# A change to a kernel

A Trainium2 kernel in Tile for eight cores. Each change is traced through the code before it is run; then its result is given, and at the end why.

## The inputs

From the reference program:

~~~python
kernel_name = 'mk_early_fusion_d1_tok_img256_r4_fdeaf4'
~~~

The reference program's inputs, by name, type and shape, before any split over the cores:

~~~text
x: bfloat16 [8, 64, 128, 64]
txt: bfloat16 [8, 32, 64]
L0_tok_W: bfloat16 [64, 1152]
L0_attn_w_qkv: bfloat16 [192, 64]
L0_attn_w_proj: bfloat16 [64, 64]
L0_attn_b_proj: bfloat16 [64]
L0_ffn_gate_w: bfloat16 [64, 8]
L0_ffn_gate_b: bfloat16 [8]
L0_ffn_W1: bfloat16 [8, 64, 128]
L0_ffn_b1: bfloat16 [8, 128]
L0_ffn_W2: bfloat16 [8, 128, 64]
L0_ffn_b2: bfloat16 [8, 64]
~~~

## The kernel

This version passes the check below.

~~~python
import numpy as np
import concourse.bass as bass
import concourse.tile as tile
from concourse import mybir
F32 = mybir.dt.float32
F16 = mybir.dt.float16
BF16 = mybir.dt.bfloat16
I32 = mybir.dt.int32
ALU = mybir.AluOpType
ACTF = mybir.ActivationFunctionType
AX = mybir.AxisListType
ENG = mybir.EngineType
SAFE = (74.0 / 64.0) ** 2
SHIFT = 0.125
def input_shard_spec():
    m = ("core_a", "core_b", "hbm")
    return {"x": (m, None, None, None), "txt": (m, None, None)}
def kernel(tc, ins, outs):
    nc = tc.nc
    x, txt = ins["x"], ins["txt"]
    out = outs[0]
    p = np.arange(16)[None, :]
    f = np.arange(9)[:, None]
    ang = 2 * np.pi * f * p / 16
    dft_np = np.concatenate([np.cos(ang) / 4, -np.sin(ang) / 4], 0).astype(np.float16)
    const_np = np.zeros((128, 324), np.float16)
    const_np[:, 0:128] = np.eye(128)
    const_np[0:64, 128:192] = const_np[0:64, 192:256] = np.eye(64) - 1.0 / 64
    const_np[64, 128:256] = 1.0 / (64 * SHIFT)
    const_np[0:64, 256:320] = np.kron(np.eye(4), np.ones((16, 16)))
    const_np[0:64, 320:324] = np.kron(np.eye(4), np.ones((16, 1)))
    c_dft = nc.inline_tensor(dft_np, name="c_dft")
    c_const = nc.inline_tensor(const_np, name="c_const")
    with (
        tc.sbuf_pool(name="const", bufs=1) as cp,
        tc.sbuf_pool(name="work", bufs=2) as wk,
        tc.sbuf_pool(name="pp", bufs=4) as ppool,
        tc.psum_pool(name="ps", bufs=2) as ps,
        tc.psum_pool(name="pm", bufs=3) as pm,
        tc.psum_pool(name="po", bufs=1) as po,
        tc.manual_schedule(engines={ENG.PE, ENG.Activation, ENG.DVE, ENG.SP}),
    ):
        eps = cp.tile([128, 1], F32, name="eps")
        nc.vector.memset(eps[:], 1e-5)
        warm = cp.tile([128, 1], F32, name="warm")
        nc.scalar.activation(warm[:], eps[:], ACTF.Sqrt)
        dft = cp.tile([18, 16], F16, name="dft")
        nc.sync.dma_start(out=dft[:], in_=c_dft[:, :])
        wf = cp.tile([18, 64, 64], BF16, name="wf")
        nc.sync.dma_start(out=wf[:], in_=ins["L0_tok_W"][:, :].rearrange("d (r c) -> r d c", r=18))
        wqkv = cp.tile([64, 3, 64], BF16, name="wqkv")
        tx = cp.tile([32, 64], BF16, name="tx")
        nc.gpsimd.dma_start(out=tx[:], in_=txt[0])
        xs = cp.tile([128, 17, 4, 64], BF16, name="xs")
        xv = x[0].rearrange("c (n h j) v -> h c n (j v)", n=16, h=2, j=4)
        xsf = xs[:].rearrange("p n j v -> p n (j v)")
        cst = cp.tile([128, 324], F16, name="cst")
        for lo, hi in ((0, 6), (6, 9), (9, 16)):
            if lo == 6:
                nc.sync.dma_start(out=cst[:], in_=c_const[:, :])
                nc.sync.dma_start(out=wqkv[:], in_=ins["L0_attn_w_qkv"][:, :].rearrange("(s r) c -> r s c", s=3))
            for h in range(2):
                nc.sync.dma_start(out=xsf[64 * h:64 * h + 64, lo:hi], in_=xv[h][:, lo:hi])
        ident = cst[:, 0:128]
        cen = cst[0:65, 128:256]
        hmask = cst[0:64, 256:320]
        hsel = cst[0:64, 320:324]
        w1r = cp.tile([65, 1032], BF16, name="w1r")
        nc.sync.dma_start(out=w1r[0:64, 0:1024].rearrange("k (e m) -> k e m", e=8), in_=ins["L0_ffn_W1"][:, :, :].rearrange("e k m -> k e m"))
        nc.sync.dma_start(out=w1r[64:65, 0:1024].rearrange("k (e m) -> k e m", e=8), in_=ins["L0_ffn_b1"][:, :].unsqueeze(0))
        nc.sync.dma_start(out=w1r[0:64, 1024:1032], in_=ins["L0_ffn_gate_w"][:, :])
        nc.sync.dma_start(out=w1r[64:65, 1024:1032], in_=ins["L0_ffn_gate_b"][:].unsqueeze(0))
        wpn = cp.tile([64, 64], BF16, name="wpn")
        nc.sync.dma_start(out=wpn[:], in_=ins["L0_attn_w_proj"][:, :])
        wpa = cp.tile([65, 64], BF16, name="wpa")
        nc.sync.dma_start(out=wpa[64:65, :], in_=ins["L0_attn_b_proj"][:].unsqueeze(0))
        w2 = cp.tile([128, 8, 64], BF16, name="w2")
        nc.sync.dma_start(out=w2[:], in_=ins["L0_ffn_W2"][:, :, :].rearrange("e k m -> k e m"))
        b2 = cp.tile([8, 64], BF16, name="b2")
        nc.sync.dma_start(out=b2[:], in_=ins["L0_ffn_b2"][:, :])
        wqT = cp.tile([64, 4, 32], BF16, name="wqT")
        wkT = cp.tile([64, 4, 32], BF16, name="wkT")
        nc.vector.memset(wqT[:], 0.0)
        nc.vector.memset(wkT[:], 0.0)
        vbd = cp.tile([128, 4, 17], F16, name="vbd")
        nc.vector.memset(vbd[:], 0.0)
        kbd = cp.tile([128, 4, 32], BF16, name="kbd")
        nc.vector.memset(kbd[:], 0.0)
        qbd = cp.tile([128, 4, 32], BF16, name="qbd")
        nc.vector.memset(qbd[:], 0.0)
        nmx = cp.tile([128, 1056], BF16, name="nmx")
        nc.vector.memset(nmx[:], 0.0)
        kone = cp.tile([128, 1], F32, name="kone")
        nc.vector.memset(kone[:], 0.0)
        for h in range(4):
            nc.vector.memset(kone[32 * h:32 * h + 1, :], 1.0)
        qm = cp.tile([128, 4, 1024], BF16, name="qm")
        nc.vector.memset(qm[:], 0.0)
        va = cp.tile([128, 8, 4, 17], F16, name="va")
        nc.gpsimd.memset(va[:, :, :, 16:17], 1.0)
        for h in range(4):
            nc.gpsimd.memset(vbd[32 * h:32 * h + 32, h, 16:17], 1.0)
        wvT = cp.tile([64, 64], BF16, name="wvT")
        for h in range(2):
            nc.gpsimd.tensor_copy(xs[64 * h:64 * h + 64, 16], xs[64:128, 15, 3:4, :].to_broadcast([64, 4, 64]))
        oT = cp.tile([65, 1056], F16, name="oT")
        identb = cp.tile([128, 128], BF16, name="identb")
        identf = cp.tile([128, 128], F32, name="identf")
        nc.gpsimd.tensor_copy(identf[:], ident)
        x2T = cp.tile([128, 1056], F16, name="x2T")
        w1c = cp.tile([128, 8, 128], F16, name="w1c")
        gwc = cp.tile([64, 8], F16, name="gwc")
        hnT = cp.tile([64, 1056], F16, name="hnT")
        q_sb = cp.tile([128, 1024], BF16, name="q_sb")
        k_sb = cp.tile([128, 1024], BF16, name="k_sb")
        h_sb = cp.tile([128, 9, 64], F32, name="h_sb")
        h1 = cp.tile([128, 9, 64], F32, name="h1")
        obs = {
            0: cp.tile([128, 5, 64], BF16, name="ob0"),
            1: cp.tile([128, 4, 64], BF16, name="ob1"),
        }
        wz = cp.tile([128, 512], BF16, name="wz")
        nc.gpsimd.memset(wz[:], 0.0)
        def warm_up(d, n):
            for _ in range(n):
                nc.tensor.matmul(d, lhsT=wz[:, 0:128], rhs=wz[:], start=True, stop=True)
        def keep_warm(n, tag):
            d = misc([128, 512], F32, "kw" + tag)
            warm_up(d[:], n)
        def misc(shape, dt, name):
            return pm.tile(shape, dt, tag="m", name=name)
        def wt_pool(shape, dt, name):
            return po.tile(shape, dt, tag="o", name=name)
        side = []
        def chain(*ops):
            for op in ops:
                op()
                if side:
                    side.pop(0)()
        def stats(src, n, tag, mv=None):
            P = src.shape[0]
            st = wk.tile([128, 4, 6], F32, name="st" + tag, tag="st")
            if mv is None:
                mv = wk.tile([128, 4, 2], F32, name="mv" + tag, tag="mv", bufs=4)
            chain(*[lambda i=i: nc.vector.bn_stats(st[:P, i, :], src[:, i, :]) for i in range(n)])
            chain(*[lambda i=i: nc.vector.bn_aggr(mv[:P, i, :], st[:P, i, :]) for i in range(n)])
            return mv
        def rstd_sqrt(mv, P, n, tag):
            v = wk.tile([128, 5], F32, name="v" + tag, tag="v")
            nc.scalar.activation(v[:P, :n], mv[:P, :n, 1], ACTF.Sqrt, bias=eps[:P])
            return v
        def rstd_recip(v, P, n, tag):
            y = wk.tile([128, 5], F32, name="y" + tag, tag="y", bufs=4)
            nc.vector.reciprocal(y[:P, :n], v[:P, :n])
            return y
        def rstd_act(mv, P, n, tag):
            return rstd_recip(rstd_sqrt(mv, P, n, tag), P, n, tag)
        def rstd_start(mv, P, n, tag):
            v = wk.tile([128, 5], F32, name="v" + tag, tag="v")
            y = wk.tile([128, 5], F32, name="y" + tag, tag="y", bufs=4)
            t = wk.tile([128, 5], F32, name="t" + tag, tag="t")
            ti = wk.tile([128, 5], I32, name="ti" + tag, tag="ti")
            chain(
                lambda: nc.vector.tensor_scalar(v[:P, :n], mv[:P, :n, 1], 1e-5, None, op0=ALU.add),
                lambda: nc.vector.tensor_scalar(ti[:P, :n], v[:P, :n].bitcast(I32), 1, None, op0=ALU.logical_shift_right),
                lambda: nc.vector.tensor_scalar(y[:P, :n].bitcast(I32), ti[:P, :n], -1.0, float(0x5F3759DF), op0=ALU.mult, op1=ALU.add),
            )
            if n == 2:
                nc.vector.tensor_scalar(v[:P, :n], v[:P, :n], -0.5, None, op0=ALU.mult)
            return y, v, t
        def rstd_step(yvt, P, n):
            y, v, t = yvt
            if n == 2:
                for i in range(2):
                    yi, vi = y[:P, i:i + 1], v[:P, i:i + 1]
                    nc.vector.scalar_tensor_tensor(t[:P, i:i + 1], yi, vi, yi, op0=ALU.mult, op1=ALU.mult)
                chain(
                    lambda: None,
                    lambda: nc.vector.scalar_tensor_tensor(y[:P, :n], t[:P, :n], 1.5, y[:P, :n], op0=ALU.add, op1=ALU.mult),
                )
                return
            chain(
                lambda: nc.vector.tensor_tensor(t[:P, :n], y[:P, :n], y[:P, :n], op=ALU.mult),
                lambda: nc.vector.scalar_tensor_tensor(t[:P, :n], t[:P, :n], -0.5, v[:P, :n], op0=ALU.mult, op1=ALU.mult),
                lambda: nc.vector.scalar_tensor_tensor(y[:P, :n], t[:P, :n], 1.5, y[:P, :n], op0=ALU.add, op1=ALU.mult),
            )
        def rstd_dve(mv, P, n, tag):
            yvt = rstd_start(mv, P, n, tag)
            rstd_step(yvt, P, n)
            rstd_step(yvt, P, n)
            return yvt[0]
        def apply(src, dst, mv, y, i0, n, pool_from=None):
            P = src.shape[0]
            for i in range(n):
                d, sr = dst[:, i], src[:, i, :]
                if len(d.shape) == 3:
                    sr = sr.unsqueeze(1).to_broadcast([P, 2, 64])
                eng = nc.gpsimd if pool_from is not None and i >= pool_from else nc.vector
                eng.tensor_scalar(d, sr, mv[:P, i0 + i, 0:1], y[:P, i0 + i:i0 + i + 1], op0=ALU.subtract, op1=ALU.mult)
        def transposes(src, n, tag, pool=None):
            P = src.shape[0]
            tp = (pool or misc)([64, 512], F16, "tp" + tag)
            for i in range(n):
                nc.tensor.transpose(tp[:, i * P:(i + 1) * P], src[:, i, :], ident[0:P, 0:P])
            return tp
        M = cp.tile([128, 2, 2, 2, 4, 16], F16, name="M")
        Mv = M[:].rearrange("p g t b j d -> p b j g d t")
        wd = cp.tile([64, 2, 64], BF16, name="wd")
        gr = wt_pool([64, 2, 64], F32, "gr")
        for g in range(2):
            mp = misc([128, 16, 16], F32, f"mp{g}")
            for dd in range(16):
                d = 32 * g + 2 * dd
                nc.tensor.matmul(mp[:, dd, :], lhsT=wf[:, d:d + 2, :].rearrange("r a c -> r (a c)"), rhs=dft[:], start=True, stop=True)
            if g == 1:
                nc.vector.tensor_copy(identb[:], ident)
                wt = ps.tile([64, 4, 64], BF16, tag="s", name="wt")
                for s in range(3):
                    nc.tensor.transpose(wt[:, s, :], wqkv[:, s, :], identb[0:64, 0:64])
            mpv = mp[:].rearrange("p d (b h j) -> p h b j d", b=2, h=2, j=4)
            for d2 in range(2):
                for h in range(2):
                    src = mpv[64 * d2:64 * d2 + 64, h]
                    dst = M[64 * h:64 * h + 64, g, d2]
                    if g == 0:
                        nc.vector.tensor_copy(dst, src)
                    else:
                        nc.scalar.copy(dst, src)
            if g == 1:
                nc.vector.tensor_scalar(wd[:, 0, :], wt[:, 0, :], 0.25, None, op0=ALU.mult)
                nc.vector.tensor_copy(wd[:, 1, :], wt[:, 1, :])
        nc.vector.tensor_scalar(wqT[:, :, 1:17], wt[:, 0, :].rearrange("p (h d) -> p h d", h=4), 0.25, None, op0=ALU.mult)
        nc.vector.tensor_copy(wkT[:, :, 1:17], wt[:, 1, :].rearrange("p (h d) -> p h d", h=4))
        wq2 = wqT[:].rearrange("p h d -> p (h d)")
        wk2 = wkT[:].rearrange("p h d -> p (h d)")
        nc.vector.tensor_copy(wvT[:], wt[:, 2, :])
        hself = cp.tile([64, 4], F32, name="hself")
        nc.gpsimd.tensor_copy(hself[:], hsel)
        nc.vector.tensor_copy(h_sb[0:32, 8, :], tx[:])
        mvt = stats(h_sb[0:32, 8:9, :], 1, "t")
        mv01 = wk.tile([128, 4, 2], F32, name="mvf01", tag="mv", bufs=4)
        hnt = wk.tile([32, 1, 64], F16, name="hnt", tag="hnt")
        def tokens(tiles, hp, t0=0):
            for t, i in enumerate(tiles, t0):
                k = 0
                for b in range(2):
                    for j in range(4):
                        for a in range(2):
                            n = 8 * (i // 4) + 4 * a + i % 4
                            nc.tensor.matmul(hp[64 * a:64 * a + 64, t, :], lhsT=xs[:, n + b, j, :], rhs=Mv[:, b, j], start=(k == 0), stop=(k == 7))
                        k += 1
        hpa = misc([128, 2, 64], F32, "hpa")
        tokens((0,), hpa)
        for i in range(2):
            nc.tensor.matmul(gr[:, i, :], lhsT=wd[:, i, :], rhs=wd[:, i, :], start=True, stop=True)
        gk = cp.tile([64, 64], F32, name="gk")
        nc.vector.tensor_tensor(gk[:], gr[:, 1, :], hmask, op=ALU.mult)
        nc.vector.tensor_tensor(gk[:], gr[:, 0, :], gk[:], op=ALU.mult)
        rs = cp.tile([64, 1], F32, name="rs")
        nc.vector.tensor_reduce(rs[:], gk[:], axis=AX.X, op=ALU.add)
        tokens((1,), hpa, 1)
        hpb = misc([128, 2, 64], F32, "hpb")
        tokens((2,), hpb)
        tokens((3,), hpb, 1)
        fs = wt_pool([1, 4], F32, "fs")
        nc.tensor.matmul(fs[:], lhsT=rs[:], rhs=hself[:], start=True, stop=True)
        tpk = ps.tile([128, 2, 512], F32, tag="s", name="tpk")
        kw = tpk[:, 1, :]
        warm_up(kw, 1)
        hp23 = wt_pool([128, 4, 64], F32, "hp23")
        tokens(range(4, 8), hp23)
        stats(hpa[:], 2, "f0", mv01[:, 0:2])
        yt = rstd_act(mvt, 32, 1, "t")
        fm = cp.tile([1, 1], F32, name="fm")
        nc.vector.tensor_reduce(fm[:], fs[:], axis=AX.X, op=ALU.max)
        flag = cp.tile([1, 1], I32, name="flag")
        nc.vector.tensor_scalar(flag[:], fm[:], SAFE, None, op0=ALU.is_gt)
        stats(hpb[:], 2, "f1", mv01[:, 2:4])
        vt01 = rstd_sqrt(mv01, 128, 4, "f01")
        nc.scalar.activation(warm[:], eps[:], ACTF.Exp)
        apply(h_sb[0:32, 8:9, :], hnt[:], mvt, yt, 0, 1)
        y01 = rstd_recip(vt01, 128, 4, "f01")
        hn01 = wk.tile([128, 4, 64], F16, name="hn01", tag="hn")
        apply(hpa[:], hn01[:, 0:2, :], mv01, y01, 0, 2)
        apply(hpb[:], hn01[:, 2:4, :], mv01, y01, 2, 2)
        mv23 = stats(hp23[:], 4, "f23")
        def front_T(c, hn):
            tp = transposes(hn, 2, f"f{c}")
            nc.vector.tensor_copy(hnT[:, 256 * c:256 * c + 256], tp[:, 0:256])
        def front_qk(c):
            cols = slice(256 * c, 256 * c + 256)
            kp = misc([128, 256], F32, f"kp{c}")
            qp = ps.tile([128, 256], F32, tag="s", name="qp0") if c == 0 else misc([128, 256], F32, f"qp{c}")
            nc.tensor.matmul(kp[:], lhsT=wk2, rhs=hnT[:, cols], start=True, stop=True)
            nc.tensor.matmul(qp[:], lhsT=wq2, rhs=hnT[:, cols], start=True, stop=True)
            return kp, qp
        def front_k(c, kq):
            cols = slice(256 * c, 256 * c + 256)
            if c == 0:
                nc.scalar.activation(k_sb[:, cols], kq[0][:], ACTF.Identity, bias=kone[:])
            else:
                nc.vector.tensor_scalar(k_sb[:, cols], kq[0][:], kone[:], None, op0=ALU.add)
        def front_q(c, kq):
            cols = slice(256 * c, 256 * c + 256)
            if c == 0:
                nc.vector.tensor_copy(q_sb[:, cols], kq[1][:])
            else:
                nc.vector.tensor_tensor(q_sb[:, cols], kq[1][:], nmx[:, cols], op=ALU.add)
            eng = nc.vector if c < 2 else nc.gpsimd
            for h in range(4):
                r = slice(32 * h, 32 * h + 32)
                eng.tensor_copy(qm[r, h, cols], q_sb[r, cols])
        tpx = [ps.tile([64, 512], F16, tag="s", name="tpx0")[:], tpk[0:64, 0, :].bitcast(F16)]
        for t in range(4):
            if t % 2 == 0:
                warm_up(kw, 1)
            if t == 2:
                unsafe = nc.values_load(flag[0:1, 0:1], engines=(ENG.PE, ENG.DVE), min_val=0, max_val=1)
            nc.tensor.transpose(tpx[t // 2][:, 128 * (t % 2):128 * (t % 2) + 128], hn01[:, t, :], ident)
        nc.tensor.transpose(tpx[1][:, 256:288], hnt[:, 0, :], ident[0:32, 0:32])
        nc.scalar.copy(hnT[:, 0:256], tpx[0][:, 0:256])
        kq0 = front_qk(0)
        front_k(0, kq0)
        front_q(0, kq0)
        nc.vector.tensor_copy(hnT[:, 256:512], tpx[1][:, 0:256])
        nc.vector.tensor_copy(hnT[:, 1024:1056], tpx[1][:, 256:288])
        nc.scalar.copy(h_sb[:, 0:2, :], hpa[:])
        nc.scalar.copy(h_sb[:, 2:4, :], hpb[:])
        nc.scalar.copy(h_sb[:, 4:8, :], hp23[:])
        def row_maxima():
            def sm(shape, dt, name):
                return ps.tile(shape, dt, tag="s", name=name)
            hnB = cp.tile([64, 1056], F16, name="hnB")
            qB = cp.tile([128, 1056], BF16, name="qB")
            kB = cp.tile([128, 1056], BF16, name="kB")
            hb = cp.tile([128, 4, 64], F16, name="hbB")
            for c in range(2):
                hc = h_sb[:, 4 * c:4 * c + 4, :]
                mv = stats(hc, 4, f"B{c}")
                y = rstd_dve(mv, 128, 4, f"B{c}")
                apply(hc, hb[:], mv, y, 0, 4)
                tp = transposes(hb[:], 4, f"B{c}", sm)
                nc.vector.tensor_copy(hnB[:, 512 * c:512 * c + 512], tp[:])
            nc.vector.tensor_copy(hnB[:, 1024:1056], hnT[:, 1024:1056])
            for lo in (0, 352, 704):
                qk = ps.tile([128, 2, 512], F32, tag="s", name=f"qkB{lo}")
                nc.tensor.matmul(qk[:, 0, 0:352], lhsT=wq2, rhs=hnB[:, lo:lo + 352], start=True, stop=True)
                nc.tensor.matmul(qk[:, 1, 0:352], lhsT=wk2, rhs=hnB[:, lo:lo + 352], start=True, stop=True)
                nc.vector.tensor_copy(qB[:, lo:lo + 352], qk[:, 0, 0:352])
                nc.vector.tensor_copy(kB[:, lo:lo + 352], qk[:, 1, 0:352])
            nm = cp.tile([128, 4, 32], BF16, name="nmB")
            nc.vector.memset(nm[:], 0.0)
            ma = cp.tile([128, 2], F32, name="maB")
            for t in range(9):
                P = 32 if t == 8 else 128
                for h in range(4):
                    r = slice(32 * h, 32 * h + 32)
                    lq = qB[r, 128 * t:128 * t + P]
                    s = ps.tile([128, 2, 512], F32, tag="s", name=f"sB{t}_{h}")
                    for j in range(2):
                        nc.tensor.matmul(s[0:P, j, :], lhsT=lq, rhs=kB[r, 512 * j:512 * j + 512], start=True, stop=True)
                    s2 = sm([128, 32], F32, f"sxB{t}_{h}")
                    nc.tensor.matmul(s2[0:P], lhsT=lq, rhs=kB[r, 1024:1056], start=True, stop=True)
                    nc.vector.tensor_reduce(ma[0:P, 0:1], s[0:P].rearrange("p a b -> p (a b)"), axis=AX.X, op=ALU.max)
                    nc.vector.tensor_reduce(ma[0:P, 1:2], s2[0:P], axis=AX.X, op=ALU.max)
                    nc.vector.tensor_tensor(ma[0:P, 0:1], ma[0:P, 0:1], ma[0:P, 1:2], op=ALU.max)
                    nc.vector.tensor_scalar(nm[0:P, h, 0:1], ma[0:P, 0:1], -1.0, None, op0=ALU.mult)
                nt = sm([128, 128], BF16, f"ntB{t}")
                nc.tensor.transpose(nt[:, 0:P], nm[0:P].rearrange("p h d -> p (h d)"), identb[0:P, 0:P])
                nc.vector.tensor_copy(nmx[:, 128 * t:128 * t + P], nt[:, 0:P])
            for h in range(4):
                nc.vector.tensor_copy(qm[32 * h:32 * h + 1, h, 0:256], nmx[32 * h:32 * h + 1, 0:256])
                nc.vector.tensor_copy(q_sb[32 * h:32 * h + 1, 0:256], nmx[32 * h:32 * h + 1, 0:256])
        with tc.If(unsafe > 0, preferred_fallthrough_block=False):
            row_maxima()
        yvt23 = rstd_start(mv23, 128, 4, "f23")
        rstd_step(yvt23, 128, 4)
        nc.gpsimd.memset(oT[64:65, :], 1.0)
        nc.gpsimd.memset(obs[0][:, 4, :], 0.0)
        def front_v(c):
            vp = misc([128, 2, 64], F32, f"vp{c}")
            for t in range(2):
                nc.tensor.matmul(vp[:, t, :], lhsT=hnT[:, 256 * c + 128 * t:256 * c + 128 * t + 128], rhs=wvT[:], start=True, stop=True)
            nc.vector.tensor_copy(va[:, 2 * c:2 * c + 2, :, 0:16], vp[:].rearrange("p t (h d) -> p t h d", h=4))
        kbd2 = kbd[:].rearrange("p h d -> p (h d)")
        qbd2 = qbd[:].rearrange("p h d -> p (h d)")
        def front_text():
            qk_t = misc([128, 128], F32, "qk_t")
            tcols = hnT[:, 1024:1056]
            nc.tensor.matmul(qk_t[:, 0:32], lhsT=wq2, rhs=tcols, start=True, stop=True)
            nc.tensor.matmul(qk_t[:, 32:64], lhsT=wk2, rhs=tcols, start=True, stop=True)
            for h in range(4):
                r = slice(32 * h, 32 * h + 32)
                nc.tensor.matmul(qk_t[r, 64:80], lhsT=tcols, rhs=wvT[:, 16 * h:16 * h + 16], start=True, stop=True)
            for h in range(4):
                r = slice(32 * h, 32 * h + 32)
                nc.vector.tensor_tensor(qbd[r, h, :], qk_t[r, 0:32], nmx[r, 1024:1056], op=ALU.add)
                nc.vector.tensor_scalar(kbd[r, h, :], qk_t[r, 32:64], kone[r], None, op0=ALU.add)
                nc.vector.tensor_copy(vbd[r, h, 0:16], qk_t[r, 64:80])
        def gen_front23():
            rstd_step(yvt23, 128, 4)
            hn = wk.tile([128, 4, 64], F16, name="hn23", tag="hn")
            apply(h_sb[:, 4:8, :], hn[:], mv23, yvt23[0], 0, 4)
            yield 2
            for c in (2, 3):
                front_T(c, hn[:, 2 * c - 4:2 * c - 2, :])
                yield 1
                kq = front_qk(c)
                front_k(c, kq)
                front_q(c, kq)
                yield 1
                front_v(c)
                yield 1
            front_text()
            yield 1
            wp = misc([64, 64], BF16, "wp")
            nc.tensor.transpose(wp[:], wpn[:], identb[0:64, 0:64])
            nc.vector.tensor_copy(wpa[0:64, :], wp[:])
            yield 1
            for j in range(2):
                we = misc([128, 512], F32, f"we{j}")
                nc.tensor.matmul(we[:], lhsT=cen, rhs=w1r[:, 512 * j:512 * j + 512], start=True, stop=True)
                nc.vector.tensor_copy(w1c[:, 4 * j:4 * j + 4, :].rearrange("p e m -> p (e m)"), we[:])
                yield 1
            wg = misc([128, 8], F32, "wg")
            nc.tensor.matmul(wg[:], lhsT=cen, rhs=w1r[:, 1024:1032], start=True, stop=True)
            nc.vector.tensor_copy(gwc[:], wg[0:64, :])
        T0 = {0: 0, 2: 4, 3: 6, 1: 8}
        NT = {0: 4, 2: 2, 3: 2, 1: 1}
        COL = {0: 0, 2: 512, 3: 768, 1: 1024}
        o_ps = {}
        started = set()
        def av(c, idx, lhsT, rhs):
            if c not in o_ps:
                o_ps[c] = misc([128, 1, 4, 17], F32, "o1") if c == 1 else po.tile([128, 4, 4, 17], F32, tag="o", name=f"o{c}")
            nc.tensor.matmul(o_ps[c][idx], lhsT=lhsT, rhs=rhs, start=c not in started, stop=False, skip_group_check=True)
            started.add(c)
        PACKED = {(0, 0, 3, 1), (0, 0, 5, 0), (2, 4, 0, 1), (2, 4, 4, 0), (3, 6, 2, 0)}
        class Unit:
            def __init__(self, c, qt, nq, kts, hp):
                self.a = (c, qt, nq, kts, hp)
            def S(self):
                c, qt, nq, kts, hp = self.a
                w = 128 * nq
                self.s = ps.tile([128, 2, 512], F32, tag="s", name=f"s{c}_{qt}_{kts[0]}_{hp}")
                for ki, kt in enumerate(kts):
                    for j in range(2):
                        h, keys, cols = 2 * hp + j, slice(128 * kt, 128 * kt + 128), slice(128 * qt, 128 * qt + w)
                        if (c, qt, kts[0], hp) in PACKED:
                            r = slice(32 * h, 32 * h + 32)
                            lhsT, rhs = k_sb[r, keys], q_sb[r, cols]
                        else:
                            lhsT, rhs = k_sb[:, keys], qm[:, h, cols]
                        nc.tensor.matmul(self.s[:, j, w * ki:w * ki + w], lhsT=lhsT, rhs=rhs, start=True, stop=True)
            def E(self):
                c, qt, nq, kts, hp = self.a
                self.p = ppool.tile([128, 2, 512], BF16, tag="pt", name=f"p{c}_{qt}_{kts[0]}_{hp}")
                nc.scalar.activation(self.p[:], self.s[:], ACTF.Exp)
            def AV(self):
                c, qt, nq, kts, hp = self.a
                w = 128 * nq
                for j in range(2):
                    h = 2 * hp + j
                    for ki, kt in enumerate(kts):
                        for t in range(nq):
                            av(c, np.s_[:, qt + t - T0[c], h, :], self.p[:, j, w * ki + 128 * t:w * ki + 128 * t + 128], va[:, kt, h, :])
        class TextKeys:
            def __init__(self, c):
                self.c = c
            def S(self):
                c = self.c
                w = 128 * NT[c]
                self.s = misc([128, 512], F32, f"sx{c}")
                nc.tensor.matmul(self.s[:, 0:w], lhsT=kbd2, rhs=q_sb[:, COL[c]:COL[c] + w], start=True, stop=True)
            def E(self):
                w = 128 * NT[self.c]
                self.p = ppool.tile([128, 512], BF16, tag="pt", name=f"px{self.c}")
                nc.scalar.activation(self.p[:, 0:w], self.s[:, 0:w], ACTF.Exp)
            def AV(self):
                for t in range(NT[self.c]):
                    av(self.c, np.s_[:, t, :, :], self.p[:, 128 * t:128 * t + 128], vbd[:])
        class TextQueries:
            def S(self):
                self.s = ps.tile([128, 8, 128], F32, tag="s", name="st")
                for kt in range(8):
                    nc.tensor.matmul(self.s[:, kt, :], lhsT=k_sb[:, 128 * kt:128 * kt + 128], rhs=qbd2, start=True, stop=True)
                self.s2 = misc([128, 128], F32, "stt")
                nc.tensor.matmul(self.s2[:], lhsT=kbd2, rhs=qbd2, start=True, stop=True)
            def E(self):
                self.p = ppool.tile([128, 8, 128], BF16, tag="pt", name="ptx")
                nc.scalar.activation(self.p[:], self.s[:], ACTF.Exp)
                self.p2 = ppool.tile([128, 128], BF16, tag="ptt", name="ptt", bufs=1)
                nc.scalar.activation(self.p2[:], self.s2[:], ACTF.Exp)
            def AV(self, heads=(0,)):
                for h in heads:
                    for kt in range(8):
                        av(1, np.s_[0:32, 0, h, :], self.p[:, kt, 32 * h:32 * h + 32], va[:, kt, h, :])
                    av(1, np.s_[0:32, 0, h, :], self.p2[:, 32 * h:32 * h + 32], vbd[:, h, :])
        cws, cwTs, cwBs = {}, {}, {}
        mvs = {k: cp.tile([128, n, 2], F32, name=f"mv_{k}") for k, n in ((0, 5), (2, 2), (3, 2))}
        zs = {k: cp.tile([128, n, 8], F32, name=f"z_{k}") for k, n in ((0, 5), (2, 2), (3, 2))}
        mks = {k: cp.tile([128, n, 8], F32, name=f"mk_{k}") for k, n in ((0, 5), (2, 2), (3, 2))}
        nc.gpsimd.memset(mvs[0][:], 1.0)
        nc.gpsimd.memset(zs[0][:], 0.0)
        nc.gpsimd.memset(mks[0][:], 0.0)
        WAIT = {0: (2, 1, 2, 1, 1, 2, 1, 2, 3), 2: (2, 1, 1, 1, 2, 1, 1, 1, 1), 3: (1,) * 9}
        cw_dram = {(c, t): nc.dram_tensor(f"cw_dram{c}_{t}", [8, w], F16) for c, t, w in ((1, 0, 32), (0, 0, 128), (0, 2, 128))}
        def post_head(on, mv, h1c, parts):
            for c, n, P, i0 in parts:
                rc = wk.tile([128, 16], F32, name=f"rc{c}", tag="rc")
                ov = o_ps[c][0:P, 0:n].rearrange("p t h d -> p (t h) d")
                nc.vector.reciprocal(rc[0:P, 0:4 * n], ov[:, :, 16])
                nc.vector.tensor_tensor(
                    on[0:P, i0:i0 + n].rearrange("p t (h d) -> p (t h) d", h=4), ov[:, :, 0:16],
                    rc[0:P, 0:4 * n].unsqueeze(2).to_broadcast([P, 4 * n, 16]), op=ALU.mult)
            yield
            for c, n, P, i0 in parts:
                tp = transposes(on[0:P, i0:i0 + n], n, f"o{c}")
                nc.vector.tensor_copy(oT[0:64, COL[c]:COL[c] + n * P], tp[:, 0:n * P])
            yield
            for c, n, P, i0 in parts:
                pj = misc([128, 4, 64], F32, f"pj{c}")
                for t in range(n):
                    nc.tensor.matmul(pj[0:P, t, :], lhsT=oT[:, COL[c] + P * t:COL[c] + P * t + P], rhs=wpa[:], start=True, stop=True)
                h1c[c] = h1[0:P, T0[c]:T0[c] + n, :]
                chain(lambda: nc.vector.tensor_tensor(h1c[c], pj[0:P, 0:n, :], h_sb[0:P, T0[c]:T0[c] + n, :], op=ALU.add))
                stats(h1c[c], n, f"p{c}", mv[0:P, i0:i0 + n])
            yield
        def post_text():
            on = wk.tile([128, 5, 64], F16, name="ont", tag="on")
            for _ in post_head(on, mvs[0], {}, [(1, 1, 32, 4)]):
                yield 1
        def post(k):
            parts = [(0, 4, 128, 0), (1, 1, 32, 4)] if k == 0 else [(k, 2, 128, 0)]
            N = 5 if k == 0 else 2
            W = WAIT[k]
            mv, z, mk = mvs[k], zs[k], mks[k]
            h1c, xns, gs = {}, {}, {}
            on = wk.tile([128, 5, 64], F16, name=f"on{k}", tag="on")
            head = post_head(on, mv, h1c, parts[:1])
            for n in range(3):
                next(head)
                yield W[n]
            if k == 0:
                h1c[1] = h1[0:32, 8:9, :]
            yvt = rstd_start(mv, 128, N, f"p{k}")
            rstd_step(yvt, 128, N)
            yield W[3]
            rstd_step(yvt, 128, N)
            y = yvt[0]
            yield W[4]
            for c, n, P, i0 in parts:
                xns[c] = wk.tile([128, n, 2, 64], F16, name=f"xn{c}", tag=f"xn{n}")
                apply(h1c[c], xns[c][0:P], mv, y, i0, n, {1: 0}.get(c))
            yield W[5]
            for c, n, P, i0 in parts:
                col = COL[c]
                tx2 = misc([128, 512], F16, f"tx{c}")
                for i in range(n):
                    nc.tensor.transpose(tx2[:, i * P:(i + 1) * P], xns[c][0:P, i].rearrange("p a d -> p (a d)"), ident[0:P, 0:P])
                nc.vector.tensor_scalar(x2T[:, col:col + n * P], tx2[:, 0:n * P], SHIFT, None, op0=ALU.add)
            yield W[6]
            for c, n, P, i0 in parts:
                g = misc([128, 4, 8], F32, f"g{c}")
                for t in range(n):
                    nc.tensor.matmul(g[0:P, t, :], lhsT=x2T[0:64, COL[c] + P * t:COL[c] + P * t + P], rhs=gwc[:], start=True, stop=True)
                m8 = wk.tile([128, 4, 8], F32, name=f"m8{c}", tag="m8")
                for t in range(n):
                    nc.vector.max(m8[0:P, t, :], g[0:P, t, :])
                nc.vector.tensor_tensor(z[0:P, i0:i0 + n], g[0:P, 0:n], m8[0:P, 0:n, 0:1].to_broadcast([P, n, 8]), op=ALU.subtract)
                nc.vector.tensor_tensor(mk[0:P, i0:i0 + n], g[0:P, 0:n], m8[0:P, 0:n, 1:2].to_broadcast([P, n, 8]), op=ALU.is_ge)
            yield W[7]
            th = wk.tile([128, 5, 8], F32, name=f"th{k}", tag="th")[:, 0:N]
            nc.scalar.activation(th, z[:], ACTF.Tanh, scale=0.5)
            dn = wk.tile([128, 5, 8], F32, name=f"dn{k}", tag="dn")[:, 0:N]
            sm = wk.tile([128, 5], F32, name=f"sm{k}", tag="sm")[:, 0:N]
            cw = cp.tile([128, N, 8], F16, name=f"cw{k}")
            ops = [
                lambda: nc.vector.tensor_scalar(dn, th, -1.0, 1.0, op0=ALU.mult, op1=ALU.add),
                lambda: nc.vector.reciprocal(dn, dn),
                lambda: nc.vector.scalar_tensor_tensor(th, th, 1.0, dn, op0=ALU.add, op1=ALU.mult),
                lambda: nc.vector.tensor_reduce(sm, th, axis=AX.X, op=ALU.add),
                lambda: nc.vector.reciprocal(sm, sm),
                lambda: nc.vector.tensor_tensor(th, th, mk[:], op=ALU.mult),
                lambda: nc.vector.tensor_tensor(cw[:], th, sm.unsqueeze(2).to_broadcast([128, N, 8]), op=ALU.mult),
            ]
            side.extend(ops)
            for c, n, P, i0 in parts:
                cws[c] = cw[:, i0:i0 + n]
            yield W[8]
            while side and k != 2:
                side.pop(0)()
            for c, n, P, i0 in parts:
                ct = misc([8, 512], F16, f"ct{c}")
                for t in range(n):
                    nc.tensor.transpose(ct[:, P * t:P * t + P], cws[c][0:P, t, :], ident[0:P, 0:P])
                cwT = cp.tile([8, 512], F16, name=f"cwT{c}")
                if k == 2:
                    yield 1
                (nc.scalar.copy if k else nc.vector.tensor_copy)(cwT[:, 0:n * P], ct[:, 0:n * P])
                cwTs[c] = cwT
                if k == 0:
                    for t in range(0, n, 2):
                        nc.sync.dma_start(out=cw_dram[c, t][:, :], in_=cwT[:, P * t:P * t + P])
            if k == 0:
                for (c, t), cd in cw_dram.items():
                    cwB = cp.tile([128, 8, cd.shape[1]], F16, name=f"cwB{c}_{t}")
                    nc.sync.dma_start(out=cwB[:], in_=cd[:, :].unsqueeze(0).to_broadcast([128, 8, cd.shape[1]]))
                    cwBs[c, t] = cwB
        accs = {}
        started = set()
        class Moe:
            def __init__(self, c, t):
                self.c, self.t, self.P, self.n = c, t, (32 if c == 1 else 128), f"{c}_{t}"
            def up(self):
                P, c0 = self.P, COL[self.c] + self.P * self.t
                self.s = ps.tile([128, 2, 4, 128], F32, tag="s", name="m" + self.n)
                for e in range(8):
                    j = e % 2
                    nc.tensor.matmul(self.s[:, j, e // 2, 0:P], lhsT=w1c[64 * j:64 * j + 64, e, :], rhs=x2T[64 * j:64 * j + 64, c0:c0 + P], start=True, stop=True)
            def gelu(self):
                P = self.P
                self.hid = wk.tile([128, 2, 4, 128], BF16, name="hid" + self.n, tag="hid", bufs=9)
                nc.scalar.activation(self.hid[:, :, :, 0:P], self.s[:, :, :, 0:P], ACTF.Gelu)
            def down(self, es=slice(0, 8)):
                P = self.P
                self.y = misc([128, 8, 64], F32, "y" + self.n)
                for e in range(8)[es]:
                    nc.tensor.matmul(self.y[0:P, e, :], lhsT=self.hid[:, e % 2, e // 2, 0:P], rhs=w2[:, e, :], start=True, stop=True)
            def scale(self, es=slice(0, 8)):
                P = self.P
                self.ys = wk.tile([128, 8, 64], BF16, name="ys" + self.n, tag="ys", bufs=5)
                cw = cws[self.c][0:P, self.t, es]
                nc.vector.tensor_tensor(self.ys[0:P, es], self.y[0:P, es], cw.unsqueeze(2).to_broadcast([P, cw.shape[1], 64]), op=ALU.mult)
            def start_acc(self):
                P, g = self.P, int(self.c > 1)
                if g not in accs:
                    accs[g] = ps.tile([128, 4, 64], F32, tag="s", name="acc1")
                self.a = accs[g][:, 4 if self.c == 1 else T0[self.c] + self.t - 4 * g, :]
            def add(self, lhsT, rhs):
                g = int(self.c > 1)
                nc.tensor.matmul(self.a[0:self.P], lhsT=lhsT, rhs=rhs, start=g == 1 and 1 not in started, stop=False, skip_group_check=True)
                started.add(g)
            def bias(self):
                P = self.P
                self.add(cwTs[self.c][:, P * self.t:P * self.t + P], b2[:])
            def acc(self, es=slice(0, 8)):
                P = self.P
                self.start_acc()
                for e in range(8)[es]:
                    self.add(identb[0:P, 0:P], self.ys[0:P, e, :])
            def pool_scale(self, js=(0, 1)):
                P = self.P
                self.hs = wk.tile([128, 2, 4, 128], BF16, name="hs" + self.n, tag="hs", bufs=3)
                cw = cwBs[self.c, self.t][:].rearrange("p (m j) q -> p j m q", j=2)
                for j in js:
                    nc.gpsimd.tensor_tensor(self.hs[:, j, :, 0:P], self.hid[:, j, :, 0:P], cw[:, j], op=ALU.mult)
            def direct(self, es=slice(0, 8)):
                P = self.P
                self.start_acc()
                for e in range(8)[es]:
                    self.add(self.hs[:, e % 2, e // 2, 0:P], w2[:, e, :])
        def residual():
            accs[0] = wt_pool([128, 5, 64], F32, "acc0")
            nc.tensor.matmul(accs[0][:, 0:4, :], lhsT=identf[:], rhs=h1[:, 0:4, :], start=True, stop=False, skip_group_check=True)
            nc.tensor.matmul(accs[0][0:32, 4, :], lhsT=identf[0:32, 0:32], rhs=h1[0:32, 8, :], start=False, stop=False, skip_group_check=True)
        def fin(g):
            if g == 0:
                nc.scalar.copy(obs[0][:, 0:4, :], accs[0][:, 0:4, :])
                nc.scalar.copy(obs[0][0:32, 4, :], accs[0][0:32, 4, :])
            else:
                for r in (slice(0, 3), slice(3, 4)):
                    nc.vector.tensor_tensor(obs[1][:, r], accs[1][:, r], h1[:, 4:8][:, r], op=ALU.add)
        ov = out[:, 0:1024, :].rearrange("r (v s a t) d -> s a v r (t d)", v=64, s=2, a=2, t=4)
        every = (cp.tile([128, 8, 320], BF16, name="every0"), cp.tile([128, 8, 256], BF16, name="every1"))
        def ship(g):
            with tc.collective(replica_groups=[list(range(8))], shared_outs=[every[g][:]], sems=1) as cc:
                (recv,) = cc.sems
                inc = cc.remote_dma_broadcast_einops(every[g][:], obs[g][:].rearrange("p t d -> p (t d)"), remote_sem=recv, repeat="R p f -> S p R f")
                cc.wait_inc(recv, inc, acquire=[every[g][:]])
        def store(g):
            for a in range(2):
                nc.sync.dma_start(out=ov[g][a], in_=every[g][64 * a:64 * a + 64, :, 0:256])
            if g == 0:
                nc.sync.dma_start(out=out[:, 1024:1056, :].rearrange("r p d -> p r d"), in_=every[0][0:32, :, 256:320])
        units = []
        for kts in ((0, 1),):
            units += [Unit(0, 0, 2, kts, 0), Unit(0, 0, 2, kts, 1), Unit(0, 2, 2, kts, 0), Unit(0, 2, 2, kts, 1)]
        for kt in range(2, 8):
            if kt == 7:
                units += [TextKeys(0), TextQueries()]
            units += [Unit(0, 0, 4, (kt,), 0), Unit(0, 0, 4, (kt,), 1)]
        e1 = len(units)
        units += [Unit(2, 4, 2, (0, 1), 0), Unit(2, 4, 2, (0, 1), 1)]
        for k in range(2, 8, 2):
            units += [Unit(2, 4, 2, (k, k + 1), 0), Unit(2, 4, 2, (k, k + 1), 1)]
        units += [TextKeys(2)]
        e2 = len(units)
        units += [Unit(3, 6, 2, (0, 1), 0), Unit(3, 6, 2, (0, 1), 1)]
        for k in range(2, 8, 2):
            units += [Unit(3, 6, 2, (k, k + 1), 0), Unit(3, 6, 2, (k, k + 1), 1)]
        units += [TextKeys(3)]
        fill = []
        def text_rest(unit):
            for h in range(1, 4):
                unit.AV((h,))
                yield 1
        def advance():
            for e in list(fill):
                e[1] -= 1
                if e[1] <= 0:
                    w = next(e[0], None)
                    if w is None:
                        fill.remove(e)
                    else:
                        e[1] = w
        units[0].S()
        kq1 = front_qk(1)
        units[0].E()
        front_q(1, kq1)
        units[1].S()
        units[1].E()
        front_v(0)
        units[2].S()
        front_k(1, kq1)
        front_v(1)
        units[0].AV()
        fill.append([gen_front23(), 0])
        nu = len(units)
        for u in range(2, nu):
            if u + 1 < nu:
                units[u + 1].S()
            units[u].E()
            if u + 1 == nu:
                kws = ps.tile([128, 2, 512], F32, tag="s", name="kws")
                warm_up(kws[:, 0, :], 1)
            units[u - 1].AV()
            if u in (e2 + 1, e2 + 5, e2 + 7):
                fill.reverse()
            for k, e in ((0, e1), (2, e2)):
                if u == e:
                    fill.insert(0, [post(k), 0])
                    if k == 0:
                        fill.insert(0, [post_text(), 2])
            if isinstance(units[u - 1], TextQueries):
                fill.append([text_rest(units[u - 1]), 1])
            if u + 1 < nu:
                advance()
        T = [Moe(1, 0), Moe(0, 0), Moe(0, 1), Moe(0, 2), Moe(0, 3), Moe(2, 0), Moe(2, 1), Moe(3, 0), Moe(3, 1)]
        p3 = post(3)
        p2 = fill.pop()[0]
        assert not fill
        def drain_side():
            while side:
                side.pop(0)()
        even, odd = slice(0, 8, 2), slice(1, 8, 2)
        units[-1].AV()
        warm_up(kws[:, 1, :], 2)
        next(p3)
        next(p2)
        T[0].up()
        next(p3)
        T[1].up()
        next(p2)
        T[0].gelu()
        T[0].pool_scale()
        next(p3)
        T[2].up()
        T[1].gelu()
        T[1].pool_scale()
        residual()
        next(p2)
        T[3].up()
        T[2].gelu()
        keep_warm(1, "b")
        next(p3)
        T[2].down()
        T[4].up()
        T[3].gelu()
        T[3].pool_scale((0,))
        next(p3)
        T[5].up()
        T[4].gelu()
        for t in range(5):
            T[t].start_acc()
            T[t].bias()
        T[6].up()
        T[5].gelu()
        next(p3)
        T[2].scale()
        next(p3)
        T[3].down(odd)
        T[0].direct()
        T[3].scale(odd)
        drain_side()
        next(p3)
        T[7].up()
        T[6].gelu()
        T[4].down()
        T[4].scale()
        T[5].down()
        T[8].up()
        next(p3)
        T[7].gelu()
        T[2].acc()
        T[6].down()
        side.pop(0)()
        T[5].scale()
        side.pop(0)()
        side.pop(0)()
        T[6].scale()
        drain_side()
        T[3].acc(odd)
        T[1].direct()
        T[4].acc()
        T[3].direct(even)
        T[8].gelu()
        fin(0)
        ship(0)
        T[7].down()
        T[7].scale()
        T[8].down()
        next(p2)
        next(p2, None)
        T[5].acc()
        T[6].acc()
        T[8].scale()
        for t in range(5, 7):
            T[t].bias()
        next(p3, None)
        T[7].acc()
        T[7].bias()
        T[8].start_acc()
        T[8].bias()
        T[8].acc()
        fin(1)
        ship(1)
        store(0)
        store(1)
~~~

## The check

Each version is built for the chip and then run in the instruction-level simulator with its race detector on. The run must end, and the outputs must be finite and agree with the reference within bounds. A version can fail by a data race, a semaphore race, a deadlock, NaN or inf, wrong values, a read of memory that it has not written, or a refusal by the build. The simulator fills memory that was never written with NaN and refuses most reads of bytes that still belong to an earlier tile. Tile gives a tile its slot at its first write; tiles of one tag take their slots in the order in which the code first writes them, while other ready work may be reordered; a deadlock over slots is found when the kernel is built.

## Change 1, to the kernel above

~~~diff
--- before.py
+++ after.py
@@ -608,7 +608,7 @@
                     nc.sync.dma_start(out=cwB[:], in_=cd[:, :].unsqueeze(0).to_broadcast([128, 8, cd.shape[1]]))
                     cwBs[c, t] = cwB
         accs = {}
-        started = set()
+        opened = {0}
         class Moe:
             def __init__(self, c, t):
                 self.c, self.t, self.P, self.n = c, t, (32 if c == 1 else 128), f"{c}_{t}"
@@ -627,9 +627,9 @@
                 self.y = misc([128, 8, 64], F32, "y" + self.n)
                 for e in range(8)[es]:
                     nc.tensor.matmul(self.y[0:P, e, :], lhsT=self.hid[:, e % 2, e // 2, 0:P], rhs=w2[:, e, :], start=True, stop=True)
-            def scale(self, es=slice(0, 8)):
+            def scale(self, es=slice(0, 8), ys=None):
                 P = self.P
-                self.ys = wk.tile([128, 8, 64], BF16, name="ys" + self.n, tag="ys", bufs=5)
+                self.ys = ys if ys is not None else wk.tile([128, 8, 64], BF16, name="ys" + self.n, tag="ys", bufs=5)
                 cw = cws[self.c][0:P, self.t, es]
                 nc.vector.tensor_tensor(self.ys[0:P, es], self.y[0:P, es], cw.unsqueeze(2).to_broadcast([P, cw.shape[1], 64]), op=ALU.mult)
             def start_acc(self):
@@ -639,8 +639,8 @@
                 self.a = accs[g][:, 4 if self.c == 1 else T0[self.c] + self.t - 4 * g, :]
             def add(self, lhsT, rhs):
                 g = int(self.c > 1)
-                nc.tensor.matmul(self.a[0:self.P], lhsT=lhsT, rhs=rhs, start=g == 1 and 1 not in started, stop=False, skip_group_check=True)
-                started.add(g)
+                nc.tensor.matmul(self.a[0:self.P], lhsT=lhsT, rhs=rhs, start=g not in opened, stop=False, skip_group_check=True)
+                opened.add(g)
             def bias(self):
                 P = self.P
                 self.add(cwTs[self.c][:, P * self.t:P * self.t + P], b2[:])
@@ -660,6 +660,13 @@
                 self.start_acc()
                 for e in range(8)[es]:
                     self.add(self.hs[:, e % 2, e // 2, 0:P], w2[:, e, :])
+        def acc_pair(a, b, ys):
+            a.start_acc()
+            g, ia, ib = int(a.c > 1), T0[a.c] + a.t, T0[b.c] + b.t
+            out2 = accs[g][:, ia - 4 * g:ib - 4 * g + 1:ib - ia, :]
+            for e in range(8):
+                nc.tensor.matmul(out2, lhsT=identb[:], rhs=ys[:, :, e, :], start=g not in opened, stop=False, skip_group_check=True)
+                opened.add(g)
         def residual():
             accs[0] = wt_pool([128, 5, 64], F32, "acc0")
             nc.tensor.matmul(accs[0][:, 0:4, :], lhsT=identf[:], rhs=h1[:, 0:4, :], start=True, stop=False, skip_group_check=True)
@@ -754,26 +761,27 @@
             while side:
                 side.pop(0)()
         even, odd = slice(0, 8, 2), slice(1, 8, 2)
+        ysp = [cp.tile([128, 2, 8, 64], BF16, name=f"ysp{g}") for g in range(2)]
         units[-1].AV()
         warm_up(kws[:, 1, :], 2)
         next(p3)
         next(p2)
         T[0].up()
+        T[1].up()
         next(p3)
-        T[1].up()
-        next(p2)
         T[0].gelu()
         T[0].pool_scale()
         next(p3)
+        next(p2)
         T[2].up()
         T[1].gelu()
         T[1].pool_scale()
         residual()
-        next(p2)
+        next(p3)
         T[3].up()
         T[2].gelu()
+        next(p2)
         keep_warm(1, "b")
-        next(p3)
         T[2].down()
         T[4].up()
         T[3].gelu()
@@ -787,7 +795,9 @@
         T[6].up()
         T[5].gelu()
         next(p3)
-        T[2].scale()
+        T[2].scale(ys=ysp[0][:, 0])
+        side.pop(0)()
+        side.pop(0)()
         next(p3)
         T[3].down(odd)
         T[0].direct()
@@ -797,22 +807,21 @@
         T[7].up()
         T[6].gelu()
         T[4].down()
-        T[4].scale()
+        T[4].scale(ys=ysp[0][:, 1])
         T[5].down()
         T[8].up()
         next(p3)
         T[7].gelu()
-        T[2].acc()
+        T[3].acc(odd)
         T[6].down()
         side.pop(0)()
-        T[5].scale()
+        T[5].scale(ys=ysp[1][:, 0])
         side.pop(0)()
         side.pop(0)()
-        T[6].scale()
+        T[6].scale(ys=ysp[1][:, 1])
         drain_side()
-        T[3].acc(odd)
         T[1].direct()
-        T[4].acc()
+        acc_pair(T[2], T[4], ysp[0])
         T[3].direct(even)
         T[8].gelu()
         fin(0)
@@ -822,8 +831,8 @@
         T[8].down()
         next(p2)
         next(p2, None)
-        T[5].acc()
-        T[6].acc()
+        acc_pair(T[5], T[6], ysp[1])
+        T[6].start_acc()
         T[8].scale()
         for t in range(5, 7):
             T[t].bias()
~~~

### Trace

1. Hunks in order.
 - `started = set()` (the second one) becomes `opened = {0}`.
 - `scale` takes an optional `ys`.
 - `add` uses `start=g not in opened`.
 - New `acc_pair` writes two columns of `accs[g]` with one matmul per expert.
 - New `ysp[0]` and `ysp[1]`, each [128,2,8,64] BF16, in `cp`.
 - The tail moves `T[1].up()`, several `next(p2)`/`next(p3)` and `T[3].acc(odd)`, adds two `side.pop(0)()`, sends four scales into `ysp`, and replaces the `acc` calls of T[2], T[4], T[5] and T[6]. `T[6].start_acc()` is added.

2. The flag set. Both old `started = set()` lines bind one local of `kernel`, so `av` and `add` shared one set. `av(1, ...)` put 1 in it, and acc1 therefore never got start in the old code. It relied on clear bits: each up matmul starts its bank again, which leaves bits only on the last column block, 384 and up, while acc1 uses columns 0 to 255. Now `av` keeps the first set, still created before the units run, and `opened` starts at {0}. Group 0 never starts in `add`; its opener is `residual`, with `start=True`. Group 1 starts once, on e=0 of `acc_pair(T[5], T[6], ysp[1])`.

3. Does that single start spoil other columns of acc1? The Trainium skill's PSUM page says the first flag clears bits over the whole bank in the written quadrants, and that a later matmul without it overwrites where the bit is clear. The start is the first write to acc1. Columns 0 and 1 get data, then e=1..7 add. `T[7].acc()` finds column 2 clear, so its e=0 overwrites and the rest add; `T[8].bias()` does the same for column 3. Nothing starts that bank again.

4. Indices in `acc_pair`. For T[2]=(0,1) and T[4]=(0,3): ia=1, ib=3, g=0, slice 1:4:2, columns 1 and 3 of `acc0` [128,5,64]. For T[5]=(2,0) and T[6]=(2,1): ia=4, ib=5, g=1, slice 0:2:1, columns 0 and 1. `out2` is [128,2,64] and the moving operand `ys[:, :, e, :]` is [128,2,64], so N=128, inside one bank. Partitions come from dim 0 and both matmul inputs are BF16. Stepped slices already occur through `odd = slice(1, 8, 2)`.

5. Who fills `ysp`? `T[2].scale(ys=ysp[0][:, 0])` and `T[4].scale(ys=ysp[0][:, 1])` use the default es, so all 8 experts of both halves are written before the pair is issued. T[5] and T[6] do the same for `ysp[1]`, before the second pair. Both are whole 128-partition tiles, and the vector writes and TensorE reads carry dependencies through the tile. Distinct names under `cp` follow the pattern of `mvs` and `obs`. Growth is 2*2048 = 4096 bytes a partition, and one `ys` user fewer per redirected scale; the large tiles (hid 18 KiB, xs, wf and qm about 8 KiB each, every 9 KiB) leave the total far under the limit.

6. Where does p2 stand at the tail? There are 18 units to e1, 27 to e2, 36 in all. `post(2)` enters at u=27; `advance` runs for u=27..34. With waits 2,1,1,1,2,1 it steps at u=27, 29, 30, 31, 32 and 34: six steps, ending after `apply`. The tail then runs #7 (x2T), #8 (gates), #9 (Tanh and seven `side` ops), #10 (transposes) and #11 (copy). The new tail still has three `next(p2)` calls early and the same two late. p3 has ten calls in both.

7. Could the new `side.pop(0)()` meet an empty list? p3 #4 now comes before p2 #9, so its chains find `side` empty and pop nothing. p2 #9 adds 7. p3 #5 calls `rstd_step` with n=2, whose chain has two ops: 5 left. The two new pops after `T[2].scale` leave 3. p3 #6 and #7 have no chain. `drain_side()` takes the remaining 3. p3 #9 then adds seven: one pop, two pops, drain of four. No pop is on an empty list.

8. Are the weights ready? `cws[2]` is bound at #9, and its last op is issued on VectorE by `drain_side()` before `T[5].scale`. `cws[3]` is finished by the second drain, before `T[7].scale`. T[2], T[3] and T[4] use post(0). `T[5].bias` needs `cwTs[2]`, set at p2 #11, before the loop. T[5].a comes from `a.start_acc()` and T[6].a from the new `T[6].start_acc()`; T[2].a and T[4].a come from the loop over five tiles.

9. PSUM slots, tag "s", two buffers: unit 34, kws, m1_0, m0_0, m0_1, and so on. `T[1].up()` now precedes only `next(p3)`, and takes the slot of kws, whose last writer is the warm-up already issued. `T[2].up()` needs m1_0 free, and `T[0].gelu()` stands before it. The later alternation is unchanged; acc1 follows `T[7].gelu()`.

10. Tag "m", three buffers: sx3, tx2, tpo3, pj3, g2, kwb, y0_1, tx3, y3, g3, y4, y5, y6, y7, y8, ct2, ct3. It is enough for each that the tiles three and more back are released: g2 needs tx2's read in p2 #7; kwb needs tpo3's copy; for y0_1, pj3 is last read in p3 #3; y3 needs y0_1, read by the `T[2].scale` issued before; y6 needs g3, read in p3 #8; y8 needs y5, read by `T[5].scale`; ct2 needs y6. Each reader is written earlier, so no wait cycle forms.

11. Tag "o": `residual` takes the one buffer after p3 #1 read o3. Work-pool tags v, t, ti, m8 and th see p2 and p3 swap steps, but no tag's order between them inverts: yp2 precedes yp3, m82 precedes m83, th2 precedes th3.

12. `T[3].acc(odd)` moves ahead of `T[6].down()`; `T[3].scale(odd)` precedes it and writes exactly the odd experts. T[2], T[4], T[1].direct and T[3].direct(even) all precede `fin(0)`. Each expert is added once.

13. Weighing: the riskiest new access is the strided pair write with the new start on acc1. It closes with `opened.add(g)` and the clear-bit overwrite for columns 2 and 3. No fault was found on any traced path, so the forecast is that the version passes.

Verdict before the run: it passes the check (chance of passing: 90 in 100).

### Result

The version passed the check.

## Why change 1 passed

A near version read memory that it had not written, or went out of bounds:

~~~text
concourse.bass_interp.WorkerFailure: Worker process crashed during simulation: 1 (exit code 1), 2 (exit code 1), 3 (exit code 1), 4 (exit code 1), 5 (exit code 1), 6 (exit code 1), 7 (exit code 1), 8 (exit code 1)
Worker 1 raised RuntimeError: Attempt to read data for psum tensor o0_985 (id: 106) accessed memory that's potentially conflicting with
- hp23_334 (line 133, id: 9)
(The other workers' errors are in this exception's `raised`, and on stderr.)
~~~

From that version to this one:

~~~diff
--- before.py
+++ after.py
@@ -609,5 +609,5 @@
                     cwBs[c, t] = cwB
         accs = {}
-        started = {0}
+        opened = {0}
         class Moe:
             def __init__(self, c, t):
@@ -640,6 +640,6 @@
             def add(self, lhsT, rhs):
                 g = int(self.c > 1)
-                nc.tensor.matmul(self.a[0:self.P], lhsT=lhsT, rhs=rhs, start=g not in started, stop=False, skip_group_check=True)
-                started.add(g)
+                nc.tensor.matmul(self.a[0:self.P], lhsT=lhsT, rhs=rhs, start=g not in opened, stop=False, skip_group_check=True)
+                opened.add(g)
             def bias(self):
                 P = self.P
@@ -666,6 +666,6 @@
             out2 = accs[g][:, ia - 4 * g:ib - 4 * g + 1:ib - ia, :]
             for e in range(8):
-                nc.tensor.matmul(out2, lhsT=identb[:], rhs=ys[:, :, e, :], start=g not in started, stop=False, skip_group_check=True)
-                started.add(g)
+                nc.tensor.matmul(out2, lhsT=identb[:], rhs=ys[:, :, e, :], start=g not in opened, stop=False, skip_group_check=True)
+                opened.add(g)
         def residual():
             accs[0] = wt_pool([128, 5, 64], F32, "acc0")
~~~

The easiest place to break is the name of the flag set. The closure `av` reads `started` when it is called, and the units run after the later line has executed. That line must therefore not rebind `started` with 0 already in it. `opened = {0}` keeps the two sets apart. `av(0, ...)` finds 0 absent, and the first matmul into `o0` has `start=c not in started` true.

The near version wrote `started = {0}`. By the code, `o0` then never started, and its matmuls went without the first flag into the slot of tag "o", a pool with `bufs=1`, that `hp23` had held. The starts of `hp23`'s last tile clear the bank, so by the PSUM page bits stay set on columns 192 to 255; the first matmul into `o0`, on columns 0 to 16, still overwrites, but those on the set columns add to, and so read, what `hp23` left. The message says exactly this: a read for `o0_985` conflicts with `hp23_334`. In the kernel before the change, the second `started = set()` was shared too, but empty, so `o0` still started.

The rule comes from the code (Python's late binding) and from the PSUM page: a matmul without the first flag adds wherever the bit is set. With the name its own, group 0 is opened by `residual` with `start=True`. Group 1 starts once, in the second `acc_pair`; by the page's rule the later columns find their bits clear and overwrite.

On a chip. No chip run of this version is shown, and a pass in the simulator leaves that open.

The trace in hindsight. The forecast was right. Step 2 decided it: it saw that both `started` lines bind one local and that `av` now keeps its own set. It did not spell out that {0} under the shared name would take the start from `o0`.

Step 10 is false at "y3 needs y0_1". With three buffers and the order kwb, y0_1, tx3, y3, the tile three back is kwb, which has only matmul writers. It is g3 that needs y0_1, read by `T[2].scale` issued before, so the conclusion stands.

The passing check settles that there is no deadlock over slots and no pop on an empty list, and, for the simulator, the strided `out2`.

To carry over. When a change seeds or renames a set that tracks PSUM starts, find every closure that reads that name when called, and check that each accumulation group's first matmul still starts, or that the first write to each of its columns finds clear bits, or, on trn2, that its region was set to 0 first and no matmul starts there.
